# A change to a kernel

A Trainium2 kernel in raw Bass. Each change is traced through the code before it is run; then its result is given, and at the end why.

## The inputs

The reference program's inputs, by name, type and shape:

~~~text
L0_attn_x: float32 [8, 1024, 256]
L0_attn_Mq: float32 [256, 512]
L0_attn_Mk: float32 [256, 512]
L0_attn_Mv: float32 [256, 256]
L0_ffn_w_gate: float32 [704, 256]
L0_ffn_w_up: float32 [704, 256]
L0_ffn_w_down: float32 [256, 704]
L1_attn_w_qkv: float32 [256, 768]
L1_attn_b_qkv: float32 [768]
L1_attn_g_q: float32 [16]
L1_attn_be_q: float32 [16]
L1_attn_g_k: float32 [16]
L1_attn_be_k: float32 [16]
L1_attn_w_proj: float32 [256, 256]
L1_attn_b_proj: float32 [256]
L1_ffn_W: float32 [256, 256]
L1_ffn_b: float32 [256]
L1_ffn_R: float32 [8, 256]
L1_ffn_A: float32 [8, 16, 256]
L1_ffn_B: float32 [8, 256, 16]
~~~

## The kernel

This version passes the check below. Parts that the changes do not touch are left out, as marked.

~~~python
from contextlib import ExitStack
import numpy as np
import concourse.bass as bass
from concourse import mybir
F32 = mybir.dt.float32
F16 = mybir.dt.float16
BF16 = mybir.dt.bfloat16
I32 = mybir.dt.int32
U32 = mybir.dt.uint32
ALU = mybir.AluOpType
ACT = mybir.ActivationFunctionType
AXX = mybir.AxisListType.X
NB = 8
NT = 8
D = 256
FI = 704
FH = FI // 2
EPS = 1e-5
EXPMASK = 0x7F800000
# ... lines 20 to 25 stand in the diff
    def __init__(self, nc, ctx):
        self.nc, self.ctx = nc, ctx
        self.engines = ("pe", "act", "dve", "pool", "sp")
        self.lanes = {s: {e: [] for e in self.engines} for s in ("load", "a", "b")}
# ... lines 30 to 38 left out
    def op(self, engine, stage, waits, call, *args, cost=None, **more):
        token = self.token_of(f"{engine}_{stage}", 1)
        if cost is None:
            n = max(int(np.prod(v.shape[1:])) for v in (*args, *more.values()) if isinstance(v, bass.AP))
            cost = 0.06 + n * {"act": 0.83, "dve": 1.04, "pool": 2.2}[engine] / 1000
        self.lanes[self.lane][engine].append(
            ([t for t in waits if t is not None], call, args, more, token, 1, cost, DELAY[engine]))
        return token
    def dma(self, stage, waits, transfers, engine="sp"):
        waits = [t for t in waits if t is not None]
        for pair in transfers:
            token = self.token_of(f"dma_{stage}", 16)
            self.lanes[self.lane][engine].append((waits, self.nc.sync.dma_start, pair, {}, token, 16, 0.05, 2.5))
            waits = []
# ... lines 53 to 59 left out
    def merge(self):
        now = dict.fromkeys(self.engines, 0.0)
        ends = {(name, 0): 0.0 for name in self.sems}
        at = {(s, e): 0 for s in self.lanes for e in self.engines}
# ... lines 64 to 72 left out
        def ready(s, e, item):
# ... lines 74 to 115 left out
        assert all(head(s, e) is None for s, e in at)
        self.model = now
    def replay(self, engine, handle):
        todo, at = self.todo[engine], 0
        seen, register = {}, None
        while at < len(todo):
# ... lines 122 to 146 left out
            at = stop + 1
    def run(self, handle, item, seen):
        waits, call, args, more, (name, _), step = item[:6]
        for token in waits:
# ... lines 151 to 154 left out
def build(nc, a, out):
    with ExitStack() as ctx:
        q = Queue(nc, ctx)
        V, S, P, T = nc.vector, nc.scalar, nc.gpsimd, nc.tensor
# ... lines 159 to 173 stand in the diff
        gb = sb("gb", [128, 4])
        half = sb("half", [128, 1])
        halfp = sb("halfp", [1, 2])
        iota = sb("iota", [128, 8])
        fl = sb("fl", [128, 16])
        flag = sb("flag", [1, 1], I32)
        x = [sb(f"x{i}", [128, NT, D]) for i in range(2)]
        def region(name, size):
            big = sb(name, [128, size], mybir.dt.uint8)
            def view(at, shape, dt=F32):
                n = int(np.prod(shape)) * (4 if dt == F32 else 2)
                assert at + n <= size
                v = big[:, at:at + n].bitcast(dt)
# ... lines 187 to 190 left out
        K = 1024
        ua = region("ua", 52 * K)
        sh = ua(36 * K, [16, 512], F16).rearrange("p (w l j) n -> p w l j n", w=2, l=2)
        qa = ua(0, [8, 512], F16)
        qb = ua(8 * K, [8, 512], F16)
        ka = ua(16 * K, [8, 512], F16)
        vv = ua(24 * K, [8, 256])
        vs = [ua((32 + i) * K, [8, 32]) for i in range(4)]
# ... lines 199 to 206 stand in the diff
        hilo = [ub((12 + 4 * i) * K, [2048], F16).rearrange("p (w l g n) -> p w l g n", w=2, l=2, g=2) for i in range(2)]
# ... lines 208 to 214 stand in the diff
        zz = sb("zz", [128, 8])
        rz = sb("rz", [128, 8])
        st, ag, var, rstd, am, sc, rs = ({s_: sb(f"{n}{s_}", sh_) for s_ in "ab"} for n, sh_ in (
            ("st", [128, NT, 6]), ("ag", [128, NT, 2]), ("var", [128, NT]), ("rstd", [128, NT]),
            ("am", [128, 64]), ("sc", [128, 64]), ("rs", [128, 64])))
        small = sb("small", [128, 512])
        nm16 = sb("nm16", [64, 2, 128], F16)
        idx = sb("idx", [128, NT, 8], U32)
        pa = ctx.enter_context(nc.psum_tensor("pa", [128, 2048], F32))
        pva = ctx.enter_context(nc.psum_tensor("pva", [128, 512], F32))
        pb = ctx.enter_context(nc.psum_tensor("pb", [128, 1024], F32))
        pvb = ctx.enter_context(nc.psum_tensor("pvb", [128, 512], F32))
        scr = nc.dram_tensor("scr", [2, 2, 2, 256, 1024], F16, kind="Internal").ap()
        class Ring:
            def __init__(self, areas):
                self.areas, self.free, self.at = areas, [None] * len(areas), -1
            def take(self):
                self.at = (self.at + 1) % len(self.areas)
                return self.at, self.areas[self.at], self.free[self.at]
        rings = {"a": Ring([pva[:, :], *(pa[:, 512 * i:512 * i + 512] for i in range(4))]),
                 "b": Ring([pvb[:, :], pb[:, 0:512], pb[:, 512:1024]])}
        def r2(w):
            return w.rearrange("(k p) n -> p k n", p=128)
        def rows(v):
            return v.rearrange("(a n) -> a n", a=1).to_broadcast([128, v.shape[0]])
        def mm(stage, waits, dst, w, m, start=True, stop=True, trans=False, shared=False):
            n = int(np.prod(m.shape[1:]))
            cost = n * (4 if w.dtype == F32 and not trans else 1) / (4 if w.shape[1] <= 32 else 1) / 2400 + 0.03
            more = {"is_transpose": True} if trans else {}
# ... lines 244 to 256 stand in the diff
        def load_x(b, waits):
            xin[b % 2] = q.dma(f"x{b % 2}", waits, [(x[b % 2][:, :, :], tiles_of(b))])
# ... lines 259 to 266 stand in the diff
        for c, name in enumerate(("g_q", "be_q", "g_k", "be_k")):
            for h in range(8):
                ld.append((
                    gb[16 * h:16 * h + 16, c:c + 1], a["L1_attn_" + name].rearrange("(n a) -> n a", a=1)))
        for e in range(8):
            ld.append((small[16 * e:16 * e + 16, 0:256], a["L1_ffn_A"][e]))
        ld.append((small[0:8, 256:512], a["L1_ffn_R"]))
        weights_in = q.dma("weights", [], ld)
        m0 = q.op("pool", "const", [], P.memset, ident[:, :], 0.0)
        ident_in = q.op("pool", "const", [m0], P.affine_select,
            out=ident[:, :], in_=ident[:, :], compare_op=ALU.not_equal, fill=1.0, base=0,
            pattern=[[-1, 128]], channel_multiplier=1)
        half_in = q.op("pool", "const", [], P.memset, half[:, :], -0.5)
        q.op("pool", "const", [], P.memset, halfp[:, :], 0.5)
        for e in range(8):
# ... lines 282 to 292 stand in the diff
            am_, sc_, rs_ = am[s_], sc[s_], rs[s_]
            def blk(v):
                return v.rearrange("p (b s) -> p b s", s=16)
            def wide(v):
                return v[0:rn, 0:nb].unsqueeze(2).to_broadcast([rn, nb, 16])
            k1 = q.op("dve", "quant_" + s_, [*waits, *tmp_free], V.tensor_reduce,
                am_[0:rn, 0:nb], blk(src), AXX, ALU.max, apply_absolute_value=True)
            k2 = q.op("dve", "quant_" + s_, [k1], V.tensor_scalar,
                sc_[0:rn, 0:nb], am_[0:rn, 0:nb], 1.0 / 6.0, 1e-12, ALU.mult, ALU.max)
            k3 = q.op("dve", "quant_" + s_, [k2], V.reciprocal, rs_[0:rn, 0:nb], sc_[0:rn, 0:nb])
            k4 = q.op("dve", "quant_" + s_, [k3], V.tensor_scalar,
                rs_[0:rn, 0:nb], rs_[0:rn, 0:nb], NUDGE, None, ALU.mult)
            k5 = q.op("dve", "quant_" + s_, [k4], V.tensor_tensor, blk(t0), blk(src), wide(rs_), ALU.mult)
            k6 = q.op("dve", "quant_" + s_, [k5], V.tensor_scalar,
                t1.bitcast(I32), t0.bitcast(I32), EXPMASK, None, ALU.bitwise_and)
            k7 = q.op("dve", "quant_" + s_, [k6], V.tensor_scalar, t1, t1, 1.0, MAGIC, ALU.max, ALU.mult)
            k8 = q.op("dve", "quant_" + s_, [k7], V.tensor_tensor, t2, t0, t1, ALU.add)
            k9 = q.op("dve", "quant_" + s_, [k8], V.tensor_tensor, t0, t2, t1, ALU.subtract)
            eng = V if last == "dve" else P
            return q.op(last, "quantised_" + s_, [k9], eng.tensor_tensor, blk(dst), blk(t0), wide(sc_), ALU.mult)
        def prep():
            ring = rings["b"]
# ... lines 315 to 326 stand in the diff
                    row[0:rn, 0:cols], src[n0:n0 + rn, :])])
                d = quant("b", row[0:rn, 0:cols], out_[0:rn, 0:cols], cols,
                                     (t0[0:rn, 0:cols], t1[0:rn, 0:cols], row[0:rn, 0:cols]),
                                     [t_in], [free_mid[n % 2]], rn=rn)
                free_in[n % 2] = d
                for c0 in range(0, cols, 128):
# ... lines 333 to 339 stand in the diff
                row = tq[4 * (n0 // 128)]
                t_in = q.dma(f"wrow{n0 // 128}", [free_in[n0 // 128]], [(
                    row[:, 0:256], a["L1_ffn_W"][n0:n0 + 128, :])])
# ... lines 343 to 356 stand in the diff
                for o in range(2) for e in range(8)])
# ... lines 358 to 374 stand in the diff
            p4, w1 = small[0:1, 0:64], small[0:1, 64:128]
            b0 = q.dma("gbrow", [t], [(
                p4[:, 16 * c:16 * c + 16], a["L1_attn_" + name].rearrange("(a n) -> a n", a=1))
                for c, name in enumerate(("g_q", "be_q", "g_k", "be_k"))])
            b1 = None
            for n, (c, d_) in enumerate(((0, 2), (0, 3), (1, 2), (1, 3))):
                b1 = q.op("dve", "bound1", [b0], V.tensor_tensor,
                    w1[:, 16 * n:16 * n + 16], p4[:, 16 * c:16 * c + 16], p4[:, 16 * d_:16 * d_ + 16], ALU.mult)
            b2 = q.op("dve", "bound1", [b1], V.tensor_reduce, fl[0:1, 8:9], w1[:, 0:16], AXX, ALU.max, apply_absolute_value=True)
            b3 = q.op("dve", "bound1", [b1], V.tensor_reduce, fl[0:1, 9:10], w1[:, 48:64], AXX, ALU.add, apply_absolute_value=True)
            b4 = q.op("dve", "bound1", [b1], V.tensor_tensor, w1[:, 16:48], w1[:, 16:48], w1[:, 16:48], ALU.mult)
            b5 = q.op("dve", "bound1", [b4], V.tensor_reduce,
                fl[0:1, 10:12], w1[:, 16:48].rearrange("p (a b) -> p a b", a=2), AXX, ALU.add)
            b6 = q.op("pool", "bound1", [b5], P.tensor_tensor, fl[0:1, 10:12], fl[0:1, 10:12], halfp[0:1, 0:2], ALU.pow)
            b7 = q.op("dve", "bound1", [b6], V.tensor_reduce, fl[0:1, 12:13], fl[0:1, 10:12], AXX, ALU.add)
# ... lines 390 to 395 left out
            F["b"]["region"] = [t, ring.free[i], d]
        ready = {}
        ln_b = [None]
        F = {s_: {"xh": [], "xT": [], "region": [], "oT": [], "nmax": [None] * 32} for s_ in "ab"}
        F["a"]["x"] = x_of_a
        def layernorm(s_, xb, xh, waits):
            for t in range(NT):
                s1 = q.op("dve", "ln_" + s_, waits[t], V.bn_stats, st[s_][:, t, :], xb[:, t, :])
                s2 = q.op("dve", "ln_" + s_, [s1], V.bn_aggr, ag[s_][:, t, :], st[s_][:, t, :])
            s3 = q.op("pool", "ln_" + s_, [s2, half_in], P.tensor_scalar,
                var[s_][:, :], ag[s_][:, :, 1], EPS, None, ALU.add)
            s4 = q.op("pool", "ln_" + s_, [s3], P.tensor_tensor,
                rstd[s_][:, :], var[s_][:, :], half[:, 0:1].to_broadcast([128, NT]), ALU.pow)
            toks = []
            for t in range(NT):
# ... lines 411 to 417 stand in the diff
                ar = area.rearrange("p (k t c) -> p k t c", k=2, t=2)
                for t in range(2):
# ... lines 420 to 430 stand in the diff
            last_x = [None] * NT
            vt = []
            for tp in range(4):
# ... lines 434 to 444 stand in the diff
            nmax_free = F["a"]["nmax"]
            def project(hf):
                for jp in range(4):
# ... lines 448 to 460 stand in the diff
            def fill(hf, parts_in, waits):
                fns = []
                for par in range(2):
                    for dst, r0, w, l in ((qa, 0, 0, 0), (qa, 64, 0, 0), (ka, 0, 1, 0), (ka, 64, 1, 1), (qb, 0, 0, 1), (qb, 64, 0, 1)):
                        fns.append((
                            dst[r0:r0 + 64, par::2, :], sh[64 * par:64 * par + 64, w, l, :, :]))
                tk = q.dma(f"fill0_{hf}", [parts_in, *waits], fns)
                sh_free[0] = tk
                return tk
            def scores(g, c, area, waits):
                o = 128 * (g % 4)
                for w_, qq in ((0, qa), (1, qb)):
                    for jh in range(2):
                        tk = mm("s0", waits, area[:, 512 * jh:512 * jh + 512], ka[:, c, o:o + 128],
# ... lines 475 to 498 left out
            def finish(g, tk):
                oT = oTs["a"]
# ... lines 501 to 548 left out
            F["a"]["region"] = [lastp, s_last]
            F["a"]["xh"] = [lastp]
            return last_x
        def ffn0(b, xb, last_x):
            ring, xT = rings["a"], xTs["a"]
            toks = layernorm("a", xb, xha, [[t] for t in last_x])
            reg = F["a"]["region"]
            dq = []
            for hf in range(2):
                xf = xha[:, 4 * hf:4 * hf + 4, :].rearrange("p t d -> p (t d)")
                dq.append(quant("a", xf, xf, 1024, tqa, [toks[4 * hf + 3], *reg]))
# ... lines 560 to 566 stand in the diff
            def gate_up(t):
                h = hh[t % 2]
                up = []
                for hv in range(2):
                    areas = []
# ... lines 572 to 622 stand in the diff
            out_ = down(NT - 1, hq)
            add(NT - 1, *out_)
            tk = out_[0]
            F["a"]["xh"] = F["a"]["region"] = [tk]
            return res
        def heads(b, xb, last_x):
            ring, xT = rings["b"], xTs["b"]
            toks = layernorm("b", xb, xhb, [[t] for t in last_x])
            ln_b[0] = toks[-1]
            reg = F["b"]["region"]
            xt = to_T("b", xhb, toks)
            tr_free, f_free, hl_free = [None, None], [None, None], [None, None]
            v_in = None
            def columns(n):
                return small[:, 64 * n:64 * n + 64]
            def norm(tp):
                nonlocal v_in
                qk, sq, _ = tqn[tp % 2]
                for t in range(2):
# ... lines 642 to 658 stand in the diff
                h = q.op("act", "hsq", [b1], S.activation, sq, qk, ACT.Square)
                h = q.op("dve", "hn", [h], V.tensor_reduce, v, sg, AXX, ALU.add)
                h = q.op("dve", "hn", [h], V.tensor_scalar, v, v, 1.0 / 16, EPS, ALU.mult, ALU.add)
                h = q.op("dve", "hn", [h], V.tensor_scalar, y.bitcast(I32), v.bitcast(I32), -0.5, float(0x5F3759DF),
                         ALU.mult, ALU.add)
                for _ in range(3):
                    h = q.op("dve", "hn", [h], V.tensor_tensor, w, y, y, ALU.mult)
                    h = q.op("dve", "hn", [h], V.scalar_tensor_tensor, w, w, -0.5, v, ALU.mult, ALU.mult)
                    h = q.op("dve", "hn", [h], V.scalar_tensor_tensor, y, w, 1.5, y, ALU.add, ALU.mult)
# ... lines 668 to 670 left out
            def spill(tp, h):
                qk, _, fq = tqn[tp % 2]
                qg = qk.rearrange("p (g d) -> p g d", d=16)
                h = q.op("dve", "hn", [h], V.tensor_tensor, qg, qg, wide(columns(4 * (tp % 2) + 2)), ALU.mult)
                hl = hilo[tp % 2]
                for w_ in range(2):
                    i, area, free = ring.take()
                    ar = area.rearrange("p (g t c) -> p g t c", g=2, t=2)
# ... lines 679 to 683 left out
                    k1 = ring.free[i] = q.op("act", "affine", [tr_free[tp % 2], f_free[tp % 2], ready["gb"]], S.activation,
                                             f, area, ACT.Identity, scale=gb[:, 2 * w_:2 * w_ + 1],
                                             bias=gb[:, 2 * w_ + 1:2 * w_ + 2])
# ... lines 687 to 695 left out
            for tp in range(4):
                nxt = norm(tp + 1) if tp < 3 else None
                k3 = spill(tp, h)
                h = nxt
            F["b"]["region"] = [k3, *tr_free, *hl_free]
            return [*hl_free, k3], v_in
        def attn1(b, xb, spills, v_in):
            ring, xT = rings["b"], xTs["b"]
            reg = F["b"]["region"]
            attn = xhb
            pvb_free, slots = [ring.free[0]], [[ring.free[1]], [ring.free[2]]]
            QS, KS = (0, 0, 1, 1), (0, 1, 0, 1)
            e_free = [reg] * 10
            last_s = []
            n_e = n_s = 0
            at_tok = [None] * NT
            oT_free = [None, None]
# ... lines 713 to 719 stand in the diff
                            dst[16 * s_:16 * s_ + 16, :, :],
                            scr[b % 2, w_, sl[s_], 128 * gi:128 * gi + 128, :].rearrange("(h d) n -> d h n", d=16)))
                qk_in = q.dma(f"fill1_{gi}", [*spills, *last_s, *reg, const_in], lqk)
                before = [*slots[0], *slots[1], *pvb_free]
                q.branch(flag[0:1, 0:1], ready["flag"], ("pe", "act", "dve", "sp"))
                pf = before
                for h in range(8):
                    for qc in range(8):
                        for kh in range(2):
                            tk = mm("sm", [qk_in, kop_ones, *pf], pb[:, 512 * kh:512 * kh + 512],
# ... lines 730 to 732 left out
                t1 = transpose("mT", pf, pb[0:64, 0:128], nmax["b"][:, :])
                n1 = q.op("act", "mhi", [t1], S.copy, nm16[:, 0, :], pb[0:64, 0:128])
                n2 = q.op("dve", "mlo", [n1], V.tensor_tensor, nm16[:, 1, :], pb[0:64, 0:128], nm16[:, 0, :], ALU.subtract)
# ... lines 736 to 748 left out
                def finish(hg, qh, tk):
                    nonlocal pvb_free
                    oT = oTs["b"][:, 512 * qh:512 * qh + 512]
# ... lines 752 to 754 left out
                    ar = pvb[:, :].rearrange("p (t h d) -> p t h d", t=4, h=4)
# ... lines 756 to 770 left out
                for hg in (2 * gi, 2 * gi + 1):
                    for qh, c in ((qh, c) for qh in range(2) for c in range(8)):
                        te, es = [], []
                        for hl in range(4):
# ... lines 775 to 780 left out
                            tk = mm("s1", [mrow, qk_in, *slots[e_ % 2]], pt,
                                    kop[0:66, h, 128 * c:128 * c + 128], qop[0:66, h, 512 * qh:512 * qh + 512])
                            tz = q.op("act", "e1", [tk, *e_free[e_]], S.activation, EB[e_], pt, ACT.Exp)
                            slots[e_ % 2] = [tz]
                            te.append(tz)
                            es.append(e_)
                        prev = (hg, qh, c, es, te)
                last_s = [tk]
                tk = run_pv(*prev)
# ... lines 790 to 806 stand in the diff
        def moe(xb, last_x):
            ring, xT = rings["b"], xTs["b"]
            toks = layernorm("b", xb, xhb, [[t] for t in last_x])
            xt = to_T("b", xhb, toks)
            p_in = q.op("pool", "xb2", [toks[-1]], P.tensor_tensor,
                xb[:, :, :], xb[:, :, :], bmoe[:, :].unsqueeze(1).to_broadcast([128, 8, 256]), ALU.add)
            def part(n):
                return small[:, 64 * n:64 * n + 64].rearrange("p (t e) -> p t e", t=8)
            lg, l8, ex, e8, gt, w2 = (part(n) for n in range(6))
            s8, d8, r8 = small[:, 384:392], small[:, 392:400], small[:, 400:408]
            hb = oTs["b"][:, :].rearrange("p (t n) -> p t n", t=8)
            w_in = ready["all"]
# ... lines 819 to 828 stand in the diff
            g3 = q.op("dve", "gate", [g2], V.tensor_reduce, s8, ex, AXX, ALU.add)
            for t in range(NT):
                m8 = q.op("dve", "gate", [g2], V.max, e8[:, t, :], ex[:, t, :])
                mi = q.op("dve", "gate", [m8], V.max_index, idx[:, t, :], e8[:, t, :], ex[:, t, :])
            it = iota[:, :].unsqueeze(1).to_broadcast([128, 8, 8])
            g4 = q.op("dve", "gate", [mi, const_in], V.tensor_tensor, w2, it, idx[:, :, 0:1].to_broadcast([128, 8, 8]), ALU.is_equal)
            g5 = q.op("dve", "gate", [mi], V.tensor_tensor, gt, it, idx[:, :, 1:2].to_broadcast([128, 8, 8]), ALU.is_equal)
            g6 = q.op("dve", "gate", [g4, g5], V.tensor_tensor, gt, gt, w2, ALU.add)
            g7 = q.op("dve", "gate", [g6], V.tensor_tensor, gt, gt, ex, ALU.mult)
            g8 = q.op("dve", "gate", [g7], V.tensor_reduce, d8, gt, AXX, ALU.add)
            g9 = q.op("dve", "gate", [g8, g3], V.scalar_tensor_tensor, d8, s8, 1e-6, d8, ALU.mult, ALU.add)
            g10 = q.op("dve", "gate", [g9], V.reciprocal, r8, d8)
            g11 = q.op("dve", "gate", [g10], V.tensor_tensor, gt, gt, r8.unsqueeze(2).to_broadcast([128, 8, 8]), ALU.mult)
# ... lines 842 to 865 stand in the diff
        x_out = [None, None]
        mid = [None, None]
        def first(b):
            xb = x[b % 2]
            toks = layernorm("a", xha, xha, [[F["a"]["x"]]] * NT)
            xt = to_T("a", xha, toks)
            r = attn0(b, xb, xt)
            mid[b % 2] = ffn0(b, xb, r)
        def second(b):
            xb = x[b % 2]
            spills, v_in = heads(b, xb, mid[b % 2])
            r = attn1(b, xb, spills, v_in)
            r = moe(xb, r)
            x_out[b % 2] = q.dma(f"out{b % 2}", [r[-1]], [(
                out[b].rearrange("(t p) d -> p t d", p=128), xb[:, :, :])])
# ... lines 881 to 931 left out
~~~

## The check

Each version is built for the chip and then run in the instruction-level simulator with its race detector on. The run must end, and the outputs must be finite and agree with the reference within bounds. A version can fail by a data race, a semaphore race, a deadlock, NaN or inf, wrong values, a read of memory that it has not written, or a refusal by the build. The simulator fills memory that was never written with NaN and refuses most reads of bytes that still belong to an earlier tile.

## Change 1, to the kernel above

~~~diff
--- before.py
+++ after.py
@@ -20,6 +20,7 @@
 MAGIC = 1.5 * 2.0 ** 22
 NUDGE = 1.0 - 2.0 ** -23
 SAFE = 60.0
+WS, AS, HS = 64.0, 16.0, 64.0
 DELAY = {"pe": 0.07, "act": 0.2, "dve": 0.12, "pool": 0.15}
 BONUS = {"load": 100.0, "a": 0.0, "b": 3.5}
 class Queue:
@@ -159,15 +160,15 @@
         def sb(name, shape, dt=F32):
             return ctx.enter_context(nc.sbuf_tensor(name, shape, dt))
         ident = sb("ident", [128, 128])
-        mq = sb("mq", [128, 2, 512])
-        mk = sb("mk", [128, 2, 512])
-        mv = sb("mv", [128, 2, 256])
-        wgu = sb("wgu", [128, 2, 2, FI])
-        wd = sb("wd", [128, 6, 256])
-        wqkv = sb("wqkv", [128, 2, 768])
-        wproj = sb("wproj", [128, 2, 256])
-        wmoe = sb("wmoe", [128, 2, 392])
-        bt = sb("bt", [128, 256])
+        mq = sb("mq", [128, 2, 2, 512], F16)
+        mk = sb("mk", [128, 2, 2, 512], F16)
+        mv = sb("mv", [128, 2, 2, 256], F16)
+        wgu = sb("wgu", [128, 2, 2, 2, FI], F16)
+        wd = sb("wd", [128, 2, 6, 256], F16)
+        wqkv = sb("wqkv", [128, 2, 2, 768], F16)
+        wproj = sb("wproj", [128, 2, 2, 256], F16)
+        wmoe = sb("wmoe", [128, 2, 2, 392], F16)
+        bt = sb("bt", [128, 2, 256], F16)
         bqkv = sb("bqkv", [128, 768])
         bproj = sb("bproj", [128, 256])
         bmoe = sb("bmoe", [128, 256])
@@ -199,8 +200,8 @@
         EA = [ua((36 + 4 * i) * K, [1024]) for i in range(4)]
         xha = ua(36 * K, [8, 256])
         tqa = [ua((24 + 4 * i) * K, [1024]) for i in range(3)]
-        hh = [ua(2816 * i, [FI]) for i in range(7)]
-        hT = ua(20 * K, [6, 128])
+        hh = [ua(3072 * i, [768]) for i in range(2)] + [ua(6144 + 2816 * i, [FI]) for i in range(5)]
+        hT = ua(20 * K, [12, 128], F16).rearrange("p (l k) c -> p l k c", l=2)
         ub = region("ub", 52 * K)
         EB = [ub(2 * K * i, [512]) for i in range(10)]
         tqn = [[ub(at * K + 4 * K * i, [1024]) for i in range(3)] for at in (0, 20)]
@@ -208,7 +209,11 @@
         qop = ub(20 * K, [8, 1024], F16)
         kop = ub(36 * K, [8, 1024], F16)
         xhb = sb("xhb", [128, NT, D])
-        xTs = {s_: sb(f"xT{s_}", [128, 2, 1024]) for s_ in "ab"}
+        raw = {"mq": ub(24 * K, [2, 512]), "mk": ub(28 * K, [2, 512]), "mv": ub(32 * K, [2, 256])}
+        xhb_flat = xhb[:, :, :].rearrange("p t d -> p (t d)")
+        raw["qkv"] = xhb_flat[:, 0:1536].rearrange("p (k n) -> p k n", k=2)
+        raw["proj"] = xhb_flat[:, 1536:2048].rearrange("p (k n) -> p k n", k=2)
+        xTs = {s_: sb(f"xT{s_}", [128, 2, 2, 1024], F16) for s_ in "ab"}
         vaug = sb("vaug", [128, NT, 16, 17])
         oTs = {"a": sb("oTa", [128, 256]), "b": sb("oTb", [128, 1024])}
         nmax = {"a": sb("nmaxa", [128, 32]), "b": sb("nmaxb", [128, 64])}
@@ -244,13 +249,20 @@
             if shared:
                 more["skip_group_check"] = True
             return q.op("pe", stage, waits, T.matmul, dst, w, m, start=start, stop=stop, cost=cost, **more)
+        def mm3(stage, waits, dst, w, m, start=True, stop=True):
+            mm(stage, waits, dst, w[0], m[0], start=start, stop=False)
+            mm(stage, [], dst, w[0], m[1], start=False, stop=False)
+            return mm(stage, [], dst, w[1], m[0], start=False, stop=stop)
+        def split(stage, waits, hi, lo, src, scale):
+            c = q.op("act", stage, waits, S.activation, hi, src, ACT.Copy, scale=scale)
+            return q.op("dve", stage, [c], V.scalar_tensor_tensor, lo, src, scale, hi, ALU.mult, ALU.subtract)
         def transpose(stage, waits, dst, src):
             n = src.shape[0]
             return mm(stage, waits, dst, src, ident[0:n, 0:n], trans=True)
         a_in = q.dma("attn0_weights", [], [
-            (mq[:, :, :], r2(a["L0_attn_Mq"])),
-            (mk[:, :, :], r2(a["L0_attn_Mk"])),
-            (mv[:, :, :], r2(a["L0_attn_Mv"]))])
+            (raw["mq"], r2(a["L0_attn_Mq"])),
+            (raw["mk"], r2(a["L0_attn_Mk"])),
+            (raw["mv"], r2(a["L0_attn_Mv"]))])
         xin = [None, None]
         def tiles_of(b):
             return a["L0_attn_x"][b].rearrange("(t p) d -> p t d", p=128)
@@ -259,8 +271,8 @@
         x_of_a = q.dma("xha", [], [(xha, tiles_of(0))])
         load_x(0, [])
         ld = []
-        ld.append((wqkv[:, :, :], r2(a["L1_attn_w_qkv"])))
-        ld.append((wproj[:, :, :], r2(a["L1_attn_w_proj"])))
+        ld.append((raw["qkv"], r2(a["L1_attn_w_qkv"])))
+        ld.append((raw["proj"], r2(a["L1_attn_w_proj"])))
         ld.append((bqkv[:, :], rows(a["L1_attn_b_qkv"])))
         ld.append((bproj[:, :], rows(a["L1_attn_b_proj"])))
         ld.append((bmoe[:, :], rows(a["L1_ffn_b"])))
@@ -282,11 +294,13 @@
             q.op("pool", "const", [], P.memset, iota[:, e:e + 1], float(e))
         q.op("pool", "const", [], P.memset, vaug[:, :, :, 16:17], 1.0)
         kop_ones = q.op("dve", "prep", [], V.memset, kop[64:66, :, :], 1.0)
-        const_in = q.op("pool", "const", [], P.memset, wd[:, 5, :], 0.0)
+        const_in = q.op("pool", "const", [], P.memset, wd[:, :, 5, :], 0.0)
         pv_zero = q.op("dve", "prep", [], V.memset, pvb[:, :], 0.0)
         rings["b"].free[0] = pv_zero
-        mq_in = q.op("dve", "prep", [a_in], V.tensor_scalar,
-            mq[:, :, :], mq[:, :, :], 0.125, None, ALU.mult)
+        mv_in = split("wmv", [a_in], mv[:, 0, :, :], mv[:, 1, :, :], raw["mv"], WS)
+        split("wmq", [a_in], mq[:, 0, :, :], mq[:, 1, :, :], raw["mq"], WS / 8)
+        mk_in = split("wmk", [a_in], mk[:, 0, :, :], mk[:, 1, :, :], raw["mk"], WS)
+        proj_in = split("wproj", [weights_in], wproj[:, 0, :, :], wproj[:, 1, :, :], raw["proj"], WS)
         def quant(s_, src, dst, n, tmp, waits, tmp_free=(), last="dve", rn=128):
             nb = n // 16
             t0, t1, t2 = tmp
@@ -315,12 +329,14 @@
             tq = [ub(2816 * i, [FI]) for i in range(8)]
             free_in, free_mid = [None, None], [None, None]
             jobs = []
+            def wsplit(waits, dst, src):
+                return split("wsplit", waits, dst[:, 0, :], dst[:, 1, :], src, WS)
             for s_, name in enumerate(("L0_ffn_w_gate", "L0_ffn_w_up")):
                 for n0 in range(0, FI, 128):
                     rn = min(128, FI - n0)
-                    jobs.append((a[name], n0, rn, 256, lambda k, w, s_=s_, n0=n0, rn=rn: wgu[:, k, s_, n0:n0 + rn]))
+                    jobs.append((a[name], n0, rn, 256, lambda k, w, s_=s_, n0=n0, rn=rn: wgu[:, :, k, s_, n0:n0 + rn]))
             for n0 in (0, 128):
-                jobs.append((a["L0_ffn_w_down"], n0, 128, FI, lambda k, w, n0=n0: wd[0:w, k, n0:n0 + 128]))
+                jobs.append((a["L0_ffn_w_down"], n0, 128, FI, lambda k, w, n0=n0: wd[0:w, :, k, n0:n0 + 128]))
             for n, (src, n0, rn, cols, put) in enumerate(jobs):
                 row, out_, t0, t1 = (tq[4 * (n % 2) + i] for i in range(4))
                 t_in = q.dma(f"wrow{n % 2}", [free_in[n % 2]], [(
@@ -333,7 +349,7 @@
                     w = min(128, cols - c0)
                     i, area, free = ring.take()
                     t = transpose("wtr", [d, free, ident_in], area[0:w, 0:rn], out_[0:rn, c0:c0 + w])
-                    ring.free[i] = q.op("act", "wcopy", [t, const_in], S.copy, put(c0 // 128, w), area[0:w, 0:rn])
+                    ring.free[i] = wsplit([t, const_in], put(c0 // 128, w), area[0:w, 0:rn])
                     free_mid[n % 2] = t
             ready["ffn"] = ring.free[i]
             for n0 in (0, 128):
@@ -343,14 +359,14 @@
                 for k in range(2):
                     i, area, free = ring.take()
                     t = transpose("wtr", [t_in, free], area[:, 0:128], row[:, k * 128:k * 128 + 128])
-                    ring.free[i] = q.op("act", "wcopy", [t], S.copy, wmoe[:, k, n0:n0 + 128], area[:, 0:128])
+                    ring.free[i] = wsplit([t], wmoe[:, :, k, n0:n0 + 128], area[:, 0:128])
                 free_in[n0 // 128] = t
             for k in range(2):
                 i, area, free = ring.take()
                 transpose("wtr", [weights_in, free], area[:, 0:128], small[:, k * 128:k * 128 + 128])
                 t = transpose("wtr", [weights_in], area[:, 128:136], small[0:8, 256 + k * 128:384 + k * 128])
-                q.op("act", "wcopy", [t], S.copy, wmoe[:, k, 264:392], area[:, 0:128])
-                ring.free[i] = q.op("act", "wcopy", [t], S.copy, wmoe[:, k, 256:264], area[:, 128:136])
+                half_way = wsplit([t], wmoe[:, :, k, 264:392], area[:, 0:128])
+                ring.free[i] = wsplit([t, half_way], wmoe[:, :, k, 256:264], area[:, 128:136])
             row = tq[0]
             t_in = q.dma("wrow0", [free_in[0]], [(
                 row[:, 256 * o + 16 * e:256 * o + 16 * e + 16], a["L1_ffn_B"][e, o * 128:(o + 1) * 128, :])
@@ -358,17 +374,19 @@
             for o in range(2):
                 i, area, free = ring.take()
                 t = transpose("wtr", [t_in, free], area[:, 0:128], row[:, 256 * o:256 * o + 128])
-                ring.free[i] = q.op("act", "wcopy", [t], S.copy, bt[:, o * 128:(o + 1) * 128], area[:, 0:128])
-            wv = wqkv[:, :, 0:512].rearrange("p k (g d) -> p k g d", d=16)
+                ring.free[i] = wsplit([t], bt[:, :, o * 128:(o + 1) * 128], area[:, 0:128])
+            wv = raw["qkv"][:, :, 0:512].rearrange("p k (g d) -> p k g d", d=16)
             bv = bqkv[:, 0:512].rearrange("p (g d) -> p g d", d=16)
             c0 = q.op("dve", "centre", [weights_in, t], V.tensor_reduce,
                       small[:, 256:320].rearrange("p (k g) -> p k g", k=2), wv, AXX, ALU.add)
             c0 = q.op("dve", "centre", [weights_in, t], V.tensor_reduce, small[:, 320:352], bv, AXX, ALU.add)
             c1 = q.op("dve", "centre", [c0], V.tensor_scalar, small[:, 256:352], small[:, 256:352], -1.0 / 16, None, ALU.mult)
-            q.op("dve", "centre", [c1], V.tensor_tensor, wv, wv,
+            c2 = q.op("dve", "centre", [c1], V.tensor_tensor, wv, wv,
                  small[:, 256:320].rearrange("p (k g) -> p k g", k=2).unsqueeze(3).to_broadcast([128, 2, 32, 16]), ALU.add)
-            ready["qkv"] = q.op("dve", "centre", [c1], V.tensor_tensor, bv, bv,
+            ready["bias"] = q.op("dve", "centre", [c1], V.tensor_tensor, bv, bv,
                                 small[:, 320:352].unsqueeze(2).to_broadcast([128, 32, 16]), ALU.add)
+            ready["qkv"] = split("wqkv", [c2], wqkv[:, 0, :, :], wqkv[:, 1, :, :], raw["qkv"], WS)
+            F["b"]["xh"] = [ready["qkv"], proj_in]
             ready["gb"] = q.op("dve", "prep", [weights_in], V.tensor_scalar,
                 gb[:, 0:2], gb[:, 0:2], 0.25, None, ALU.mult)
             ready["all"] = ring.free[i]
@@ -411,7 +429,7 @@
                 toks.append(q.op("dve", "lnout_" + s_, [s4, *F[s_]["xh"]], V.tensor_scalar,
                     xh[:, t, :], xb[:, t, :], ag[s_][:, t, 0:1], rstd[s_][:, t:t + 1], ALU.subtract, ALU.mult))
             return toks
-        def to_T(s_, src, toks):
+        def to_T(s_, src, toks, scale=1.0):
             got, ring, xT = [], rings[s_], xTs[s_]
             for tp in range(4):
                 i, area, free = ring.take()
@@ -420,11 +438,17 @@
                     for k in range(2):
                         tk = transpose("tT_" + s_, [toks[2 * tp + t], free, ident_in], ar[:, k, t, :],
                                        src[:, 2 * tp + t, k * 128:(k + 1) * 128])
-                got.append(q.op("act", "xT_" + s_, [tk, *F[s_]["xT"]], S.copy,
-                    xT[:, :, 256 * tp:256 * tp + 256].rearrange("p k (t c) -> p k t c", t=2), ar))
+                hi, lo = (xT[:, l, :, 256 * tp:256 * tp + 256].rearrange("p k (t c) -> p k t c", t=2) for l in range(2))
+                got.append(split("xT_" + s_, [tk, *F[s_]["xT"]], hi, lo, ar, scale))
                 ring.free[i] = got[-1]
             F[s_]["xh"] = [tk]
             return got
+        def columns_of(xT, k, t):
+            return parts(xT, k, slice(128 * t, 128 * t + 128))
+        def add_to(stage, waits, dst, area, scale):
+            return q.op("dve", stage, waits, V.scalar_tensor_tensor, dst, area, scale, dst, ALU.mult, ALU.add)
+        def parts(v, k, *at):
+            return [v[(slice(None), l, k, *at)] for l in range(2)]
         def attn0(b, xb, xt):
             ring, xT = rings["a"], xTs["a"]
             reg = F["a"]["region"]
@@ -434,11 +458,11 @@
                 i, area, free = ring.take()
                 for t in range(2):
                     for k in range(2):
-                        tk = mm("v0", [xt[tp], free, a_in], area[:, 256 * t:256 * t + 256],
-                                xT[:, k, 128 * (2 * tp + t):128 * (2 * tp + t) + 128], mv[:, k, :],
+                        tk = mm3("v0", [xt[tp], free, mv_in], area[:, 256 * t:256 * t + 256],
+                                 columns_of(xT, k, 2 * tp + t), parts(mv, k, slice(0, 256)),
                                 start=(k == 0), stop=(k == 1))
-                ring.free[i] = q.op("act", "v0", [tk, *reg], S.copy,
-                    vv[:, 2 * tp:2 * tp + 2, :], area.rearrange("p (t n) -> p t n", t=2))
+                ring.free[i] = q.op("act", "v0", [tk, *reg], S.activation,
+                    vv[:, 2 * tp:2 * tp + 2, :], area.rearrange("p (t n) -> p t n", t=2), ACT.Copy, scale=1 / WS)
                 vt.append(ring.free[i])
             pva_free = [None]
             sh_free = [None]
@@ -448,13 +472,12 @@
                     for w, wt in ((0, mq), (1, mk)):
                         i, area, free = ring.take()
                         for k in range(2):
-                            tk = mm("qk0", [xt[2 * hf], xt[2 * hf + 1], free, mq_in, a_in], area,
-                                    wt[:, k, 128 * jp:128 * jp + 128], xT[:, k, 512 * hf:512 * hf + 512],
+                            tk = mm3("qk0", [xt[2 * hf], xt[2 * hf + 1], free, mk_in], area,
+                                     parts(wt, k, slice(128 * jp, 128 * jp + 128)),
+                                     parts(xT, k, slice(512 * hf, 512 * hf + 512)),
                                     start=(k == 0), stop=(k == 1))
-                        c = q.op("act", "hi0", [tk, sh_free[0], *reg], S.copy, sh[:, w, 0, jp, :], area)
-                        c2 = q.op("dve", "lo0", [c], V.tensor_tensor,
-                            sh[:, w, 1, jp, :], area, sh[:, w, 0, jp, :], ALU.subtract)
-                        ring.free[i] = c2
+                        c2 = ring.free[i] = split("qk0", [tk, sh_free[0], *reg], sh[:, w, 0, jp, :], sh[:, w, 1, jp, :],
+                                                  area, 1 / WS)
                 if hf == 1:
                     F["a"]["xT"] = [tk]
                 return c2
@@ -560,7 +583,8 @@
             xt = to_T("a", xha, [dq[0]] * 4 + [dq[1]] * 4)
             if b + 1 < NB:
                 F["a"]["x"] = q.dma("xha", [*F["a"]["xh"], *dq], [(xha, tiles_of(b + 1))])
-            zero = q.op("pool", "hzero", reg, P.memset, hT[:, 5, :], 0.0)
+            for h in hh[0:2]:
+                zero = q.op("pool", "hzero", reg, P.memset, h[:, FI:768], 0.0)
             th_free, h_free, hT_free, q_free = [None, None], [None, None], None, None
             res = []
             w_in = ready["ffn"]
@@ -572,51 +596,45 @@
                     for s_ in range(2):
                         i, area, free = ring.take()
                         for k in range(2):
-                            tk = mm("gu", [xt[t // 2], free, w_in], area[:, 0:FH], xT[:, k, 128 * t:128 * t + 128],
-                                    wgu[:, k, s_, FH * hv:FH * hv + FH], start=(k == 0), stop=(k == 1))
+                            tk = mm3("gu", [xt[t // 2], free, w_in], area[:, 0:FH], columns_of(xT, k, t),
+                                     parts(wgu, k, s_, slice(FH * hv, FH * hv + FH)), start=(k == 0), stop=(k == 1))
                         areas.append((i, area, tk))
                     (ig, ga, mg), (iu, au, mu) = areas
                     th = hh[2 + hv]
                     t1 = q.op("act", "tanh", [mg, th_free[hv], *reg], S.activation,
-                        th[:, 0:FH], ga[:, 0:FH], ACT.Tanh, scale=0.5)
+                        th[:, 0:FH], ga[:, 0:FH], ACT.Tanh, scale=0.5 / WS)
                     t2 = q.op("dve", "silu", [t1], V.scalar_tensor_tensor,
                         th[:, FH:2 * FH], th[:, 0:FH], 1.0, ga[:, 0:FH], ALU.add, ALU.mult)
                     ring.free[ig] = t2
                     th_free[hv] = q.op("dve", "h", [t2, mu, h_free[t % 2]], V.scalar_tensor_tensor,
-                        h[:, FH * hv:FH * hv + FH], th[:, FH:2 * FH], 0.5, au[:, 0:FH], ALU.mult, ALU.mult)
+                        h[:, FH * hv:FH * hv + FH], th[:, FH:2 * FH], 0.5 / WS ** 2, au[:, 0:FH], ALU.mult, ALU.mult)
                     ring.free[iu] = th_free[hv]
                     up.append(th_free[hv])
                 return up
             def down(t, hq):
                 nonlocal hT_free
                 h = hh[t % 2]
-                for half_ in range(2):
+                for k0, k1 in ((0, 4), (4, 6)):
                     i, area, free = ring.take()
-                    for k in (range(4) if half_ == 0 else range(4, 6)):
-                        w = 128 if k < 5 else 64
-                        tk = transpose("hT", [hq, free], area[0:w, 128 * (k % 4):128 * (k % 4) + 128], h[:, 128 * k:128 * k + w])
-                    if half_ == 0:
-                        cp = q.op("act", "hT", [tk, hT_free, zero], S.copy,
-                            hT[:, 0:4, :], area.rearrange("p (k c) -> p k c", k=4))
-                    else:
-                        q.op("act", "hT", [tk], S.copy, hT[:, 4, :], area[:, 0:128])
-                        cp = q.op("act", "hT", [tk], S.copy, hT[0:64, 5, :], area[0:64, 128:256])
-                    ring.free[i] = cp
+                    for k in range(k0, k1):
+                        tk = transpose("hT", [hq, free, zero], area[:, 128 * (k - k0):128 * (k - k0) + 128], h[:, 128 * k:128 * k + 128])
+                    ar = area[:, 0:128 * (k1 - k0)].rearrange("p (k c) -> p k c", c=128)
+                    cp = ring.free[i] = split("hT", [tk, hT_free], hT[:, 0, k0:k1, :], hT[:, 1, k0:k1, :], ar, HS)
                 h_free[t % 2] = tk
                 i, area, free = ring.take()
                 for k in range(6):
-                    tk = mm("down", [cp, free], area[:, 0:256], hT[:, k, :], wd[:, k, :], start=(k == 0), stop=(k == 5))
+                    tk = mm3("down", [cp, free], area[:, 0:256], parts(hT, k, slice(0, 128)), parts(wd, k, slice(0, 256)), start=(k == 0), stop=(k == 5))
                 hT_free = tk
                 return tk, i, area
             def add(t, tk, i, area):
-                res.append(q.op("dve", "x2", [tk], V.tensor_tensor, xb[:, t, :], xb[:, t, :], area[:, 0:256], ALU.add))
+                res.append(add_to("x2", [tk], xb[:, t, :], area[:, 0:256], 1 / (WS * HS)))
                 ring.free[i] = res[-1]
             hq = None
             for t in range(NT):
                 up = gate_up(t)
                 if t:
                     out_ = down(t - 1, hq)
-                hq = quant("a", hh[t % 2], hh[t % 2], FI, hh[4:7], up, last="dve")
+                hq = quant("a", hh[t % 2][:, 0:FI], hh[t % 2][:, 0:FI], FI, hh[4:7], up, last="dve")
                 if t:
                     add(t - 1, *out_)
             F["a"]["xT"] = [up[-1]]
@@ -642,17 +660,15 @@
                     tt = 2 * tp + t
                     i, area, free = ring.take()
                     for k in range(2):
-                        m1 = mm("qkv", [xt[tp], free, ready["qkv"]], area, xT[:, k, 128 * tt:128 * tt + 128],
-                                wqkv[:, k, 0:512], start=(k == 0), stop=(k == 1))
-                    b1 = ring.free[i] = q.op("dve", "bias", [m1, tr_free[tp % 2], *reg], V.tensor_tensor,
-                                             qk[:, 512 * t:512 * t + 512], area, bqkv[:, 0:512], ALU.add)
+                        m1 = mm3("qkv", [xt[tp], free, ready["qkv"]], area, columns_of(xT, k, tt), parts(wqkv, k, slice(0, 512)), start=(k == 0), stop=(k == 1))
+                    b1 = ring.free[i] = q.op("dve", "bias", [m1, tr_free[tp % 2], ready["bias"], *reg], V.scalar_tensor_tensor,
+                                             qk[:, 512 * t:512 * t + 512], area, 1 / WS, bqkv[:, 0:512], ALU.mult, ALU.add)
                     i2, area2, free2 = ring.take()
                     for k in range(2):
-                        m2 = mm("qkv", [free2], area2[:, 0:256], xT[:, k, 128 * tt:128 * tt + 128],
-                                wqkv[:, k, 512:768], start=(k == 0), stop=(k == 1))
-                    v_in = ring.free[i2] = q.op("dve", "bias", [m2, const_in, *reg], V.tensor_tensor,
-                                                vaug[:, tt, :, 0:16], area2[:, 0:256].rearrange("p (h d) -> p h d", d=16),
-                                                bqkv[:, 512:768].rearrange("p (h d) -> p h d", d=16), ALU.add)
+                        m2 = mm3("qkv", [free2], area2[:, 0:256], columns_of(xT, k, tt), parts(wqkv, k, slice(512, 768)), start=(k == 0), stop=(k == 1))
+                    v_in = ring.free[i2] = q.op("dve", "bias", [m2, const_in, *reg], V.scalar_tensor_tensor,
+                                                vaug[:, tt, :, 0:16], area2[:, 0:256].rearrange("p (h d) -> p h d", d=16), 1 / WS,
+                                                bqkv[:, 512:768].rearrange("p (h d) -> p h d", d=16), ALU.mult, ALU.add)
                 F["b"]["xT"] = [m2]
                 sg = sq.rearrange("p (g d) -> p g d", d=16)
                 v, y, w = (columns(4 * (tp % 2) + n) for n in range(1, 4))
@@ -713,7 +729,7 @@
             for gi in range(2):
                 lqk = [(
                     qop[64 + c:65 + c, :, :].rearrange("a h (c n) -> a (h c) n", n=128),
-                    wd[64:128, 5, 0:64].bitcast(F16)) for c in range(2)]
+                    wd[64:128, 0, 5, 0:128]) for c in range(2)]
                 for s_ in range(4):
                     for w_, dst, sl in ((0, qop, QS), (1, kop, KS)):
                         lqk.append((
@@ -790,17 +806,16 @@
             F["b"]["oT"] = [*oT_free]
             ring.free = [pvb_free[0], slots[0][0], slots[1][0]]
             F["b"]["region"] = [tk, *last_s]
-            xt = to_T("b", attn, at_tok)
+            xt = to_T("b", attn, at_tok, AS)
             p_in = q.op("pool", "xb1", [mid[b % 2][-1], ln_b[0]], P.tensor_tensor,
                 xb[:, :, :], xb[:, :, :], bproj[:, :].unsqueeze(1).to_broadcast([128, 8, 256]), ALU.add)
             res = []
             for t in range(NT):
                 i, area, free = ring.take()
                 for k in range(2):
-                    tk = mm("proj", [xt[t // 2], free], area[:, 0:256], xT[:, k, 128 * t:128 * t + 128], wproj[:, k, :],
-                            start=(k == 0), stop=(k == 1))
-                res.append(q.op("dve", "x3", [tk, p_in], V.tensor_tensor,
-                    xb[:, t, :], xb[:, t, :], area[:, 0:256], ALU.add))
+                    tk = mm3("proj", [xt[t // 2], free, proj_in], area[:, 0:256], columns_of(xT, k, t),
+                             parts(wproj, k, slice(0, 256)), start=(k == 0), stop=(k == 1))
+                res.append(add_to("x3", [tk, p_in], xb[:, t, :], area[:, 0:256], 1 / (WS * AS)))
                 ring.free[i] = res[-1]
             F["b"]["xT"] = [tk]
             return res
@@ -819,10 +834,9 @@
             for t in range(NT):
                 i, area, free = ring.take()
                 for k in range(2):
-                    tk = mm("rt", [xt[t // 2], free, w_in], area[:, 0:136], xT[:, k, 128 * t:128 * t + 128],
-                            wmoe[:, k, 256:392], start=(k == 0), stop=(k == 1))
-                c0 = q.op("dve", "lg", [tk], V.tensor_copy, lg[:, t, :], area[:, 0:8])
-                c1 = ring.free[i] = q.op("act", "hb", [tk, c0, *F["b"]["oT"]], S.copy, hb[:, t, :], area[:, 8:136])
+                    tk = mm3("rt", [xt[t // 2], free, w_in], area[:, 0:136], columns_of(xT, k, t), parts(wmoe, k, slice(256, 392)), start=(k == 0), stop=(k == 1))
+                c0 = q.op("dve", "lg", [tk], V.tensor_scalar, lg[:, t, :], area[:, 0:8], 1 / WS, None, ALU.mult)
+                c1 = ring.free[i] = q.op("act", "hb", [tk, c0, *F["b"]["oT"]], S.activation, hb[:, t, :], area[:, 8:136], ACT.Copy, scale=1 / WS)
                 mx = q.op("dve", "lg", [c0], V.max, l8[:, t, :], lg[:, t, :])
             g1 = q.op("dve", "gate", [mx], V.tensor_tensor, ex, lg, l8[:, :, 0:1].to_broadcast([128, 8, 8]), ALU.subtract)
             g2 = q.op("act", "gate", [g1], S.activation, ex, ex, ACT.Exp)
@@ -842,24 +856,24 @@
             hg_ = oTs["b"][:, :].rearrange("p (g r) -> p g r", r=16)
             g12 = q.op("dve", "gh", [g11, c1], V.tensor_tensor,
                 hg_, hg_, small[:, 256:320].unsqueeze(2).to_broadcast([128, 64, 16]), ALU.mult)
-            ght = tqn[0][0]
+            ght = ub(0, [2, 1024], F16)
             cps = []
             for hf in range(2):
                 i, area, free = ring.take()
                 for t in range(4):
                     t1 = transpose("ghT", [g12, free], area[:, 128 * t:128 * t + 128], hb[:, 4 * hf + t, :])
-                cps.append(q.op("act", "ghT", [t1, *F["b"]["region"]], S.copy, ght[:, 512 * hf:512 * hf + 512], area))
+                cps.append(split("ghT", [t1, *F["b"]["region"]], ght[:, 0, 512 * hf:512 * hf + 512], ght[:, 1, 512 * hf:512 * hf + 512], area, 1.0))
                 ring.free[i] = cps[-1]
             F["b"]["oT"] = [t1]
             res = []
             for t in range(NT):
                 i, area, free = ring.take()
                 for k in range(2):
-                    mm("base", [free], area[:, 0:256], xT[:, k, 128 * t:128 * t + 128], wmoe[:, k, 0:256],
-                       start=(k == 0), stop=False)
-                tk = mm("base", [cps[t // 4]], area[:, 0:256], ght[:, 128 * t:128 * t + 128], bt[:, :], start=False, stop=True)
-                res.append(q.op("dve", "x4", [tk, p_in], V.tensor_tensor,
-                    xb[:, t, :], xb[:, t, :], area[:, 0:256], ALU.add))
+                    mm3("base", [free], area[:, 0:256], columns_of(xT, k, t), parts(wmoe, k, slice(0, 256)),
+                        start=(k == 0), stop=False)
+                tk = mm3("base", [cps[t // 4]], area[:, 0:256], [ght[:, l, 128 * t:128 * t + 128] for l in range(2)],
+                         [bt[:, l, :] for l in range(2)], start=False, stop=True)
+                res.append(add_to("x4", [tk, p_in], xb[:, t, :], area[:, 0:256], 1 / WS))
                 ring.free[i] = res[-1]
             F["b"]["xT"] = F["b"]["region"] = [tk]
             return res
~~~

### Trace

1. The hunks, in diff order.
- Constants: `WS`, `AS`, `HS`.
- Weight tiles become F16 with a hi/lo axis.
- `hh` and `hT` are laid out again in `ua`.
- `raw` views lie in `ub` and `xhb`; `xTs` becomes F16 [128,2,2,1024].
- New `mm3` and `split`; the weight DMAs go to `raw`.
- `const_in` clears `wd[:, :, 5, :]`; four new splits come before `prep`.
- `prep`: copies become `wsplit`, centring acts on raw, and `ready["bias"]` and `F["b"]["xh"]` are added.
- `to_T` takes a scale; `parts`, `columns_of` and `add_to` are new.
- `attn0`: `mm3`, with scaled evacuation.
- `ffn0`: padding columns of `h`, two transpose groups, split `hT`.
- `heads`, `attn1` and `moe`: `mm3`, rescaled adds, a new zero source for `qop`, and `ght` in F16.

2. Space. Each weight doubles its count and halves its element, so bytes do not change: `mq` is 2·2·512·2 = 4096, as 2·512·4 was, and `xTs` stays at 8192. In `ua`, `hh[0]` is 0–3072 and `hh[1]` 3072–6144. The five others end at 6144+5·2816 = 20224, below `hT` at 20480. `hT` holds 12·128·2 = 3072 bytes and ends at 23552, below `tqa` at 24576. No overlap.

3. Do the raw weights in `ub` meet the scratch of `prep`? `raw["mq"]` is 24K–28K, `mk` 28K–32K, `mv` 32K–34K. `tq` ends at 8·2816 = 22528, below 24576. The early memset of `kop` starts at 36K. The first later writer is `norm`, through `tqn[1]` at 20K–32K. Its input comes from `mid`, hence from `attn0`, whose matmuls wait for `mv_in` and `mk_in`. The raw reads are over by then.

4. `qk0` waits for `mk_in` alone, yet reads `mq`. Is `mq` complete? The ACT order is mv hi, mq hi, mk hi, and DVE has the lo parts in that order. `mk_in` is the completion of the DVE `wmk`, behind `wmq` on the same queue. The Trainium skill's PSUM page calls the ScalarE and VectorE queues strict FIFO, so a later completion covers the earlier write. Each lo also waits for its hi through `[c]`. The remaining exposure is a detector that demands the exact semaphore; no printed line shows such a rule.

5. `raw["qkv"]` takes columns 0–1536 of flat `xhb` and `raw["proj"]` 1536–2048, which fills 8·256 exactly. Could `lnout_b` overwrite them early? `prep` sets `F["b"]["xh"] = [ready["qkv"], proj_in]`, and `layernorm` waits on `*F[s_]["xh"]`. The token `ready["qkv"]` follows `c2`, the centring. The new wait list closes this.

6. Centring: `c2` writes raw columns 0:512 of each k, and `split("wqkv", [c2], ...)` reads all 768. The bias now has its own token; `b1` waits for `ready["bias"]`. The V bias columns 512:768 are not centred and arrived with `weights_in`, which precedes `c0`. Both inputs are ready.

7. `split` operands: ACT reads PSUM or SBUF and writes F16 in SBUF; DVE reads the same source and one SBUF tensor and computes `src*scale - hi`. That keeps to one PSUM tensor input. ACT and DVE touch the same bank, but DVE waits for `c`. When small's area is read by two splits, the second has `[t, half_way]`, so its ACT read does not meet the first one's DVE read. Does PE reuse the bank early? `ring.free[i]` is the DVE token, later than the ACT read. No bank conflict.

8. `mm3` by hand for k=0: hi·hi with start true, then hi·lo and lo·hi with start false. For k=1 all three have start false and the last carries stop. In `v0`, t=0 closes before t=1 starts in the same bank, so the second `first_mm` clears bits of a finished group only. In `base`, six matmuls with stop false are followed by three with start false, the last closing. Both operands are F16 and the output is F32 PSUM of at most 512 columns.

9. Indexing. `parts(wgu, k, s_, slice)` gives `wgu[:, l, k, s_, ...]`, which matches the `put` slice `wgu[:, :, k, s_, ...]`. For `wd`, the put slice `wd[0:w, :, k, n0:n0+128]` under `dst[:, 0, :]` is [w,128], which equals `area[0:w, 0:128]`. `ready["ffn"]` is the last DVE split of `wgu` and `wd`, behind all their others.

10. Padding in `down`. Columns 704:768 of both `h` tiles are cleared by two pool memsets after `reg`. At t=0, k=5 transposes columns 640:768 and waits for `zero`, the second increment of that stage. The quantiser and `h` writes stop at column 704, so the zeros last through t=7. The next batch clears them again, after its `attn0` has used `qa` over the same bytes; `F["a"]["region"]` carries the last PE token into that. The second group writes 256 columns and `hT[:, l, 4:6, :]` takes all of them, so nothing unwritten is read.

11. Reuse of `hT`: tile t's split waits for `hT_free`, the last down matmul of t-1. `h_free[t % 2]` is taken after the k=5 transpose, before the next write into that `h`. Order holds.

12. The zero source: `wd[64:128, 0, 5, 0:128]` is 64 rows of 128 F16, the same 64×128 as the `qop` row viewed `(h c) n`. The down weights at k=5 write only rows 0:64, so rows 64:128 stay zero. `const_in` is in the waits of `fill1`.

13. Scales. q: WS/8 at the weight, 1/WS at the split, leaving 1/8. Gate: tanh takes 0.5/WS; silu holds (tanh+1)·WS·g; times 0.5/WS² and WS·u gives 0.5·g·u·(tanh+1). Down: HS·WS against `1 / (WS * HS)`. Proj: AS·WS. Router logits and `hb`: 1/WS each. Base: `xT` at 1 with `wmoe` at WS, and `ght` at 1 with `bt` at WS, so the shared 1/WS is right.

14. Could precision or range break the values? The hi and lo parts carry about 22 bits and only lo·lo is dropped. Overflow in F16 needs |h| above 1023 or a weight above it; normalised activations are far below. Four-bit rounding and the top-2 choice are sensitive to small differences, but the error is near fp32's own. This is a residual risk that no line closes.

15. `ght` is `ub(0, [2, 1024], F16)`, 4096 bytes, the extent of `tqn[0][0]`; its split waits for `F["b"]["region"]`. The `xT` rewrites wait for `F[s_]["xT"]`, and `lo` inherits that through `c`. New stages add roughly fourteen semaphores; the total cannot be formed from the printed lines.

16. No fault was traced. The riskiest new access is the parking of raw qkv and proj weights in `xhb`, closed by `F["b"]["xh"] = [ready["qkv"], proj_in]`. Next comes `mq` read behind `mk_in`, closed by FIFO completion. Left over are numeric sensitivity and the unseen scheduler. The forecast is that the version passes.

Verdict before the run: it passes the check (chance of passing: 80 in 100).

### Result

The version passed the check.

## Why change 1 passed

A near version failed with a data race:

~~~text
PsumBankConflict: PSUM bank conflict (core 0): DVE READ(pb) and the earlier Activation READ(pb) both use PSUM bank 5, partitions 0-31, and nothing orders them: the earlier instruction is Activation instruction #102 and engine DVE is only synchronized with Activation instructions through #101.
Prior Instruction I-26329 : ACT Activation out=[dt.float16@wmoe_set+256:[[1568, 128], [1, 8]]] in=[dt.float32@pb_set+128:[[1024, 128], [1, 8]], 0, 64, 0] func=ActivationFunctionType.Copy  update:S[act_wsplit]++1
[cut]
~~~

From that version to this one:

~~~diff
--- before.py
+++ after.py
@@ -366,6 +366,6 @@
                 transpose("wtr", [weights_in, free], area[:, 0:128], small[:, k * 128:k * 128 + 128])
                 t = transpose("wtr", [weights_in], area[:, 128:136], small[0:8, 256 + k * 128:384 + k * 128])
-                wsplit([t], wmoe[:, :, k, 264:392], area[:, 0:128])
-                ring.free[i] = wsplit([t], wmoe[:, :, k, 256:264], area[:, 128:136])
+                half_way = wsplit([t], wmoe[:, :, k, 264:392], area[:, 0:128])
+                ring.free[i] = wsplit([t, half_way], wmoe[:, :, k, 256:264], area[:, 128:136])
             row = tq[0]
             t_in = q.dma("wrow0", [free_in[0]], [(
~~~

The rule comes from the message: a DVE and an ACT read of one PSUM bank and the same partitions must be ordered. The PSUM page of the Trainium skill agrees, reads against reads included.

`split` issues an ACT read of its source and then a DVE read that waits only for that ACT read. In `prep`, two `wsplit` calls take their sources from one bank: `area[:, 0:128]` and `area[:, 128:136]`.

In the near version the second call waits only for `[t]`. Its ACT read can therefore run while the first call's DVE read is still in the bank. The message fits: Activation #102 reads `pb_set+128`, eight columns, and writes `wmoe_set+256`, which is the k=0 hi part of `wmoe[:, :, k, 256:264]`. DVE is synchronised only through #101, likely the first call's ACT read, so the unnamed DVE read is likely that call's lo part.

This version names the first call's token `half_way` and passes `[t, half_way]`. `split` hands its waits to the ACT instruction, so that read starts after the first DVE read has completed. The first pair is ordered by `[c]`, and `ring.free[i]` is the last DVE token, which keeps PE out until both calls are done. On a chip: not run.

The trace in hindsight. The forecast was right. Step 7 decided it: it quotes `[t, half_way]` and says the second ACT read does not meet the first DVE read, which is the conflict in the near version's message. Step 16 ranks the `xhb` parking and `mq` behind `mk_in` as riskiest instead; the near version's run shows the narrow spot was the shared bank of step 7. The pass settles, in the simulator, step 4's doubt about the detector and `mk_in` and step 14's about precision and range; it also settles step 15's about semaphore space. Step 14 rested on a guess about magnitudes, and step 15's total and step 16's scheduler rest on left-out lines.

To carry over. When a one-engine PSUM evacuation becomes an ACT read followed by a DVE read, look for places that evacuate one bank in several calls, and check that each later call's ACT read waits for the earlier call's DVE read, even at disjoint columns.
